# A change to a kernel

A Trainium2 kernel in Tile for eight cores. Each change is traced through the code before it is run; then its result is given, and at the end why.

## The reference

~~~python
import numpy as np
import jax
import jax.numpy as jnp
def _softmax(x, axis=-1):
    return jax.nn.softmax(x, axis=axis)
def _gelu(x):
    return jax.nn.gelu(x, approximate=True)
def _silu(x):
    return jax.nn.silu(x)
def _sigmoid(x):
    return jax.nn.sigmoid(x)
def _layernorm(x, axis=-1, eps=1e-05):
    m = jnp.mean(x, axis=axis, keepdims=True)
    v = jnp.var(x, axis=axis, keepdims=True)
    return (x - m) / jnp.sqrt(v + eps)
def _scatter_add(tgt, idx, src, axis=0):
    return tgt.at[idx].add(src)
def _segment_sum(src, seg, n):
    return jax.ops.segment_sum(src, seg, n)
kernel_name = 'mk_macaron_d1_jaxref_r4_0c7779'
def setup_float32(seed: int=0):
    np.random.seed(seed)
    _w = jnp.asarray
    def _L0_attn_setup():
        import math
        import jax, jax.numpy as jnp
        import numpy as np
        D_MODEL = 256
        N_HEADS = 16
        D_K = D_MODEL // N_HEADS
        D_C = 64
        B, S = (2, 512)
        key = jax.random.key(0)
        ks = jax.random.split(key, 7)
        sd = lambda fan_in: 1.0 / math.sqrt(fan_in)
        return {'x': jax.random.normal(ks[0], (B, S, D_MODEL), dtype=jnp.float32), 'W_dq': jax.random.uniform(ks[1], (D_MODEL, D_C), minval=-sd(D_MODEL), maxval=sd(D_MODEL), dtype=jnp.float32), 'W_uq': jax.random.uniform(ks[2], (D_C, N_HEADS * D_K), minval=-sd(D_C), maxval=sd(D_C), dtype=jnp.float32), 'W_dkv': jax.random.uniform(ks[3], (D_MODEL, D_C), minval=-sd(D_MODEL), maxval=sd(D_MODEL), dtype=jnp.float32), 'W_uk': jax.random.uniform(ks[4], (D_C, N_HEADS * D_K), minval=-sd(D_C), maxval=sd(D_C), dtype=jnp.float32), 'W_uv': jax.random.uniform(ks[5], (D_C, N_HEADS * D_K), minval=-sd(D_C), maxval=sd(D_C), dtype=jnp.float32), 'W_o': jax.random.uniform(ks[6], (N_HEADS * D_K, D_MODEL), minval=-sd(N_HEADS * D_K), maxval=sd(N_HEADS * D_K), dtype=jnp.float32)}
    _L0_attn_in = _L0_attn_setup()
    def _L0_ffn_setup():
        import jax, jax.numpy as jnp
        import numpy as np
        E = 8
        K = 2
        S = 1
        THRESHOLD = 0.7
        NORM_TOPK = True
        H = 256
        F = 256
        B, SEQ = (2, 256)
        key = jax.random.key(0)
        k1, k2, k3, k4, k5 = jax.random.split(key, 5)
        hidden_states = jax.random.normal(k1, (B, SEQ, H), jnp.float32)
        gate_weight = jax.random.normal(k2, (E, H), jnp.float32) * 0.02
        gate_up_proj = jax.random.normal(k3, (E, 2 * F, H), jnp.float32) * 0.02
        down_proj = jax.random.normal(k4, (E, H, F), jnp.float32) * 0.02
        sim = jax.random.uniform(k5, (E, E), jnp.float32)
        sim = (sim + sim.T) / 2.0
        sim = sim.at[jnp.arange(E), jnp.arange(E)].set(1.0)
        return {'hidden_states': hidden_states, 'gate_weight': gate_weight, 'gate_up_proj': gate_up_proj, 'down_proj': down_proj, 'similarity_matrix': sim}
    _L0_ffn_in = _L0_ffn_setup()
    _d = {'L0_attn_x': _L0_attn_in['x'], 'L0_attn_W_dq': _L0_attn_in['W_dq'], 'L0_attn_W_uq': _L0_attn_in['W_uq'], 'L0_attn_W_dkv': _L0_attn_in['W_dkv'], 'L0_attn_W_uk': _L0_attn_in['W_uk'], 'L0_attn_W_uv': _L0_attn_in['W_uv'], 'L0_attn_W_o': _L0_attn_in['W_o'], 'L0_ffn_gate_weight': _L0_ffn_in['gate_weight'], 'L0_ffn_gate_up_proj': _L0_ffn_in['gate_up_proj'], 'L0_ffn_down_proj': _L0_ffn_in['down_proj'], 'L0_ffn_similarity_matrix': _L0_ffn_in['similarity_matrix']}
    _x0 = _d['L0_attn_x']
    _d['L0_attn_x'] = jax.random.normal(jax.random.fold_in(jax.random.key(0), 1), (4, 1024, 256), dtype=_x0.dtype)
    del _x0
    return _d
def reference_float32(L0_attn_x, L0_attn_W_dq, L0_attn_W_uq, L0_attn_W_dkv, L0_attn_W_uk, L0_attn_W_uv, L0_attn_W_o, L0_ffn_gate_weight, L0_ffn_gate_up_proj, L0_ffn_down_proj, L0_ffn_similarity_matrix):
    def _L0_attn_ref(x, W_dq, W_uq, W_dkv, W_uk, W_uv, W_o):
        import math
        import jax, jax.numpy as jnp
        import numpy as np
        D_MODEL = 256
        N_HEADS = 16
        D_K = D_MODEL // N_HEADS
        D_C = 64
        B, S = (2, 512)
        Bx, Sx, _ = x.shape
        c_q = x @ W_dq
        Q = (c_q @ W_uq).reshape(Bx, Sx, N_HEADS, D_K)
        c_kv = x @ W_dkv
        K = (c_kv @ W_uk).reshape(Bx, Sx, N_HEADS, D_K)
        V = (c_kv @ W_uv).reshape(Bx, Sx, N_HEADS, D_K)
        scores = jnp.einsum('bqhd,bkhd->bhqk', Q, K) / math.sqrt(D_K)
        causal = jnp.tril(jnp.ones((Sx, Sx), dtype=bool))
        scores = jnp.where(causal, scores, -jnp.inf)
        attn = jax.nn.softmax(scores, axis=-1)
        out = jnp.einsum('bhqk,bkhd->bqhd', attn, V).reshape(Bx, Sx, N_HEADS * D_K)
        return out @ W_o
    def _L0_ffn_ref(hidden_states, gate_weight, gate_up_proj, down_proj, similarity_matrix):
        import jax, jax.numpy as jnp
        import numpy as np
        E = 8
        K = 2
        S = 1
        THRESHOLD = 0.7
        NORM_TOPK = True
        H = 256
        F = 256
        B, SEQ = (2, 256)
        b, s, h = hidden_states.shape
        x = hidden_states.reshape(-1, h)
        N = x.shape[0]
        logits = x @ gate_weight.T
        probs = jax.nn.softmax(logits.astype(jnp.float32), axis=-1)
        top_w, top_i = jax.lax.top_k(probs, K)
        if NORM_TOPK:
            top_w = top_w / jnp.clip(jnp.sum(top_w, -1, keepdims=True), 1e-12)
        primary_mask = jnp.zeros((E,), bool).at[top_i[:, :S].reshape(-1)].set(True)
        sim = jnp.where(primary_mask[None, :], similarity_matrix.astype(jnp.float32), -jnp.inf)
        best_j = jnp.argmax(sim, axis=-1)
        best_sim = jnp.max(sim, axis=-1)
        ids = jnp.arange(E)
        expert_map = jnp.where(~primary_mask & (best_sim >= THRESHOLD), best_j, ids)
        rerouted = expert_map[top_i]
        rows = jnp.arange(N)[:, None]
        dense = jnp.zeros((N, E), top_w.dtype).at[rows, rerouted].add(top_w)
        fw, fi = jax.lax.top_k(dense, K)
        combine = jnp.zeros((N, E), fw.dtype).at[rows, fi].add(jnp.where(fw > 0, fw, 0.0))
        gu = jnp.einsum('nh,efh->enf', x, gate_up_proj)
        g, u = jnp.split(gu, 2, axis=-1)
        hmid = jax.nn.silu(g) * u
        y = jnp.einsum('enf,ehf->enh', hmid, down_proj)
        out = jnp.einsum('ne,enh->nh', combine, y)
        return out.reshape(b, s, h)
    x = L0_attn_x
    x = x + 0.5 * _L0_ffn_ref(_layernorm(x, axis=-1), L0_ffn_gate_weight, L0_ffn_gate_up_proj, L0_ffn_down_proj, L0_ffn_similarity_matrix)
    x = x + _L0_attn_ref(_layernorm(x, axis=-1), L0_attn_W_dq, L0_attn_W_uq, L0_attn_W_dkv, L0_attn_W_uk, L0_attn_W_uv, L0_attn_W_o)
    x = x + 0.5 * _L0_ffn_ref(_layernorm(x, axis=-1), L0_ffn_gate_weight, L0_ffn_gate_up_proj, L0_ffn_down_proj, L0_ffn_similarity_matrix)
    return x
_drawn_inputs = setup_float32
def setup_float32(seed=0):
    import zlib
    import numpy as np
    out = dict(_drawn_inputs(seed))
    spreads = {}
    factors = {'L0_attn_W_dq': 8.0,
     'L0_attn_W_uq': 8.0,
     'L0_attn_W_dkv': 3.416,
     'L0_attn_W_uk': 8.0,
     'L0_attn_W_uv': 3.472,
     'L0_attn_W_o': 3.519,
     'L0_ffn_gate_weight': 5.39,
     'L0_ffn_gate_up_proj': 4.695,
     'L0_ffn_down_proj': 4.695}
    for name, (base, spread) in spreads.items():
        noise = np.random.default_rng([zlib.crc32(name.encode()), seed]).standard_normal(out[name].shape)
        drawn = base * np.exp(spread * noise) if base else spread * noise
        out[name] = jnp.asarray(drawn.astype(out[name].dtype))
    for name, factor in factors.items():
        out[name] = (out[name] * factor).astype(out[name].dtype)
    return out
def setup_inputs():
    return {k: jnp.asarray(v).astype(jnp.bfloat16) for k, v in setup_float32(0).items()}
def reference(**inputs):
    out = reference_float32(**{k: v.astype(jnp.float32) for k, v in inputs.items()})
    return jax.tree.map(lambda v: v.astype(jnp.bfloat16), out)
~~~

## The kernel

This version passes the check below.

~~~python
from collections import deque
import numpy as np
import concourse.bass as bass
from concourse import mybir
F16 = mybir.dt.float16
BF = mybir.dt.bfloat16
F32 = mybir.dt.float32
U32 = mybir.dt.uint32
ALU = mybir.AluOpType
ACT = mybir.ActivationFunctionType
AX = mybir.AxisListType
GROUPS = [list(range(8))]
BIG = 60000.0
def input_shard_spec():
    return {"L0_attn_x": (("core_a", "core_b"), None, None)}
class K:
    pass
def load_consts(k):
    nc, cp = k.nc, k.cp
    pid = nc.partition_id()
    k.par = pid % 2
    k.bat = pid // 2
    x = k.ins["L0_attn_x"]
    k.x = cp.tile([128, 4, 256], BF, name="x")
    xv = x[0].rearrange("(t i p) d -> p i t d", t=4, i=128, p=2)
    nc.sync.dma_start(out=k.x[:, 0:2], in_=xv[bass.ds(k.par, 1), :, 0:2].squeeze(0))
    nc.scalar.dma_start(out=k.x[:, 2:4], in_=xv[bass.ds(k.par, 1), :, 2:4].squeeze(0))
    cst = np.zeros((128, 521), np.float16)
    cst[:, 0:128] = np.eye(128)
    cst[:, 256:264] = np.arange(8)
    cst[16::32, 264] = 1.0
    for q in range(64):
        cst[q, 265 + q : 521 : 64] = 1.0
    cc = cp.tile([128, 521], F16, name="cst")
    nc.sync.dma_start(out=cc[:], in_=nc.inline_tensor(cst, name="c_cst")[:, :])
    k.id16 = cc[:, 0:128]
    k.sel = cc[:, 265:521]
    k.idb = cp.tile([128, 128], BF, name="idb")
    nc.vector.tensor_copy(k.idb[:], k.id16)
    k.mhalf = cp.tile([128, 4], F32, name="mhalf")
    nc.vector.memset(k.mhalf[:], -0.5)
    warm = cp.tile([128, 4], F32, name="warm")
    nc.scalar.activation(warm[:], k.mhalf[:], ACT.Silu)
    k.Vaug = cp.tile([128, 8, 16, 17], F16, name="Vaug")
    nc.vector.memset(k.Vaug[:, :, :, 16:17], 1.0)
    k.P = []
    for Tp in range(2):
        p = cp.tile([128, 2, 8, 4, 128], F16, name=f"P{Tp}")
        nc.vector.memset(p[:, :, 0, :, 0:64], 0.0)
        k.P.append(p)
    k.KT = cp.tile([128, 4, 4, 1024], F16, name="KT")
    k.L = []
    for Tp in range(2):
        q = cp.tile([128, 2, 128], F16, name=f"L{Tp}")
        nc.vector.memset(q[:], 0.0)
        k.L.append(q)
    k.Wuk = cp.tile([64, 16, 32], BF, name="Wukp")
    k.Wuq = cp.tile([128, 16, 32], BF, name="Wuqp")
    nc.vector.memset(k.Wuk[:], 0.0)
    nc.vector.memset(k.Wuq[:], 0.0)
    k.zero = cp.tile([128, 512], F16, name="zero")
    nc.vector.memset(k.zero[:], 0.0)
    g, d = k.ins["L0_ffn_gate_up_proj"], k.ins["L0_ffn_down_proj"]
    gw = cp.tile([8, 256], BF, name="gw")
    nc.scalar.dma_start(out=gw[:], in_=k.ins["L0_ffn_gate_weight"][:, :])
    k.wg, k.wdn = [], []
    for e in range(0, 8, 2):
        wn = k.wp.tile([128, 2, 4, 256], BF, tag="wng", name="wng", bufs=4)
        nc.sync.dma_start(out=wn[:], in_=g[e : e + 2].rearrange("e (t p) h -> p e t h", p=128))
        k.wg += [wn[:, 0], wn[:, 1]]
    for e in range(0, 8, 4):
        wn = k.wp.tile([128, 4, 2, 256], BF, name="wnd", bufs=2)
        nc.sync.dma_start(out=wn[:], in_=d[e : e + 4].rearrange("e (t p) f -> p e t f", p=128))
        k.wdn += [wn[:, i] for i in range(4)]
    k.sim = cp.tile([8, 8], BF, name="sim")
    nc.sync.dma_start(out=k.sim[:], in_=k.ins["L0_ffn_similarity_matrix"][:, :])
    k.gw = gw
    k.wgT = cp.tile([128, 8, 2, 512], BF, name="wgT")
    k.wdT = cp.tile([128, 8, 2, 256], BF, name="wdT")
    k.cc = cc
    k.id32 = cp.tile([8, 8], F32, name="id32")
    nc.vector.tensor_copy(k.id32[:], k.id16[0:8, 0:8])
    k.iota8 = cp.tile([128, 8], F32, name="iota8")
    nc.vector.tensor_copy(k.iota8[:], cc[:, 256:264])
    k.kbias = cp.tile([128, 1], F32, name="kbias")
    nc.vector.tensor_copy(k.kbias[:], cc[:, 264:265])
    k.ones = cp.tile([128, 16], F16, name="ones")
    nc.vector.memset(k.ones[:], 1.0)
def gate_T(k):
    nc, cp = k.nc, k.cp
    mean = cp.tile([8, 1], F32, name="gmean")
    nc.vector.tensor_reduce(mean[:], k.gw[:], axis=AX.X, op=ALU.add)
    nc.vector.tensor_scalar(mean[:], mean[:], 1.0 / 256, None, ALU.mult)
    gc = cp.tile([8, 256], F32, name="gc")
    nc.vector.tensor_scalar(gc[:], k.gw[:], mean[:], None, ALU.subtract)
    gh = cp.tile([8, 2, 256], F16, name="gh")
    nc.vector.tensor_copy(gh[:, 0], gc[:])
    nc.vector.tensor_tensor(gh[:, 1], gc[:], gh[:, 0], ALU.subtract)
    k.gT = cp.tile([128, 2, 2, 8], F16, name="gT")
    gp = k.sm.tile([128, 2, 2, 8], F16, tag="sm", name="gp")
    for i in range(2):
        for hk in range(2):
            nc.tensor.transpose(gp[:, i, hk], gh[:, i, 128 * hk : 128 * hk + 128], k.id16[0:8, 0:8])
    nc.vector.tensor_copy(k.gT[:], gp[:])
def attn_consts(k):
    nc, cp = k.nc, k.cp
    for T in range(4):
        for g in range(4):
            nc.gpsimd.memset(k.KT[:, T, g].bitcast(F32), 0.0)
    m = np.zeros((2, 128, 640), np.float16)
    q, kk = np.arange(64)[:, None], np.arange(128)[None, :]
    for p in range(2):
        one = np.where(2 * (kk % 64) + kk // 64 > 2 * q + p, -BIG, 0.0).astype(np.float16)
        m[p, 0:64, 256:384] = one
        m[p, 0:64, 384:512] = -BIG
        m[p, 64:128, 384:512] = one
        m[p, :, 512:640] = np.tile(one, (2, 1))
    mk = cp.tile([128, 640], F16, name="mask")
    mt = nc.inline_tensor(m, name="c_mask")
    nc.sync.dma_start(out=mk[:], in_=mt[bass.ds(k.par, 1), :, :].squeeze(0))
    k.mrow = mk[:, 0:512]
    k.maskq = mk[:, 512:640]
    k.Wd = cp.tile([128, 2, 128], BF, name="Wdc")
    nc.gpsimd.dma_start(out=k.Wd[:, :, 0:64], in_=k.ins["L0_attn_W_dkv"].rearrange("(t p) c -> p t c", p=128))
    nc.gpsimd.dma_start(out=k.Wd[:, :, 64:128], in_=k.ins["L0_attn_W_dq"].rearrange("(t p) c -> p t c", p=128))
    wuk = cp.tile([64, 256], BF, name="wuk")
    wuq = cp.tile([128, 256], BF, name="wuq")
    k.wuv = cp.tile([64, 256], BF, name="wuv")
    nc.sync.dma_start(out=wuk[:], in_=k.ins["L0_attn_W_uk"][:, :])
    nc.sync.dma_start(out=wuq[64:128, :], in_=k.ins["L0_attn_W_uq"][:, :])
    nc.sync.dma_start(out=k.wuv[:], in_=k.ins["L0_attn_W_uv"][:, :])
    k.wo = cp.tile([128, 2, 256], BF, name="wo")
    nc.sync.dma_start(out=k.wo[:], in_=k.ins["L0_attn_W_o"].rearrange("(t p) c -> p t c", p=128))
    nc.gpsimd.tensor_copy(k.Wuk[:, :, 0:16], wuk.rearrange("p (h d) -> p h d", d=16))
    nc.gpsimd.tensor_scalar(
        k.Wuq[64:128, :, 0:16], wuq[64:128, :].rearrange("p (h d) -> p h d", d=16), 0.25, 1.0, ALU.mult, ALU.mult
    )
def transpose_expert(k, e):
    nc = k.nc
    pg = k.mm.tile([128, 2, 512], BF, tag="mm", name="pg")
    for hk in range(2):
        for t in range(4):
            nc.tensor.transpose(pg[:, hk, 128 * t : 128 * t + 128], k.wg[e][:, t, 128 * hk : 128 * hk + 128], k.idb[:])
    if e % 2:
        nc.vector.tensor_copy(k.wgT[:, e], pg[:])
    else:
        nc.scalar.copy(k.wgT[:, e], pg[:])
def transpose_down(k, e):
    nc = k.nc
    pd = k.mm.tile([128, 2, 2, 256], BF, tag="mm", name="pd")
    for i in range(2):
        for fk in range(2):
            for t in range(2):
                nc.tensor.transpose(
                    pd[:, i, fk, 128 * t : 128 * t + 128], k.wdn[e + i][:, t, 128 * fk : 128 * fk + 128], k.idb[:]
                )
    nc.vector.tensor_copy(k.wdT[:, e : e + 2], pd[:])
class LN:
    def __init__(self, k, src, ts):
        nc, wp = k.nc, k.wp
        self.k = k
        mv = wp.tile([128, 2, 2], F32, name="mv", bufs=2)
        for i, t in enumerate(ts):
            st = wp.tile([128, 6], F32, name="st", bufs=2)
            nc.vector.bn_stats(st[:], src[:, t])
            nc.vector.bn_aggr(mv[:, i], st[:])
        rs = self.rs = wp.tile([128, 2], F32, name="rs", bufs=2)
        ve = wp.tile([128, 2], F32, name="ve", bufs=2)
        nc.vector.tensor_scalar(ve[:], mv[:, :, 1], 1e-5, None, ALU.add)
        self.pow = nc.gpsimd.tensor_tensor(rs[:], ve[:], k.mhalf[:, 0:2], ALU.pow)
        self.xh = wp.tile([128, 2, 256], F16, name="xh", bufs=2)
        for i, t in enumerate(ts):
            nc.vector.tensor_scalar(
                self.xh[:, i], src[:, t], mv[:, i, 0:1], rs[:, i : i + 1], ALU.subtract, ALU.mult
            )
    def high(self, copy=None):
        self.hi = transposed(self.k, self.xh, F16, "hT", copy)
        return self
def transposed(k, xh, dt, name, copy=None):
    nc = k.nc
    pt = k.sm.tile([128, 2, 256], dt, tag="sm", name="lnpt")
    xT = k.wp.tile([128, 2, 256], dt, name=name, bufs=2)
    for hk in range(2):
        for t in range(2):
            nc.tensor.transpose(
                pt[:, hk, 128 * t : 128 * t + 128],
                xh[:, t, 128 * hk : 128 * hk + 128],
                k.id16 if dt == F16 else k.idb[:],
            )
    (copy or nc.vector.tensor_copy)(xT[:], pt[:])
    return xT
class Route:
    def __init__(self, k, src, ts, c, W, oh):
        self.k, self.src, self.ts, self.c, self.W, self.oh = k, src, ts, c, W, oh
    def split(self):
        k, nc, wp = self.k, self.k.nc, self.k.wp
        if self.src.dtype == BF:
            return
        t0, t1 = self.ts
        assert t1 > t0
        pair = self.src[:, t0 : t1 + 1 : t1 - t0]
        self.hl = wp.tile([128, 2, 2, 256], F16, name="hl", bufs=1)
        nc.gpsimd.tensor_copy(self.hl[:, 0], pair)
        nc.gpsimd.tensor_tensor(self.hl[:, 1], pair, self.hl[:, 0], ALU.subtract)
    def turn(self, copy=None):
        k = self.k
        if self.src.dtype == BF:
            t0, t1 = self.ts
            self.xT = [transposed(k, self.src[:, t0 : t1 + 1 : t1 - t0], BF, "rT")]
        else:
            self.xT = [transposed(k, self.hl[:, i], F16, "rT", copy) for i in range(2)]
    def choose(self):
        k, nc, wp, c, oh = self.k, self.k.nc, self.k.wp, self.c, self.oh
        lg = k.sm.tile([128, 2, 8], F32, tag="sm", name="lg")
        terms = [(x, i) for x in self.xT for i in range(2)]
        for t in range(2):
            n = 0
            for xT, i in terms:
                for hk in range(2):
                    nc.tensor.matmul(
                        lg[:, t],
                        lhsT=xT[:, hk, 128 * t : 128 * t + 128],
                        rhs=k.gT[:, i, hk],
                        start=n == 0,
                        stop=n == 2 * len(terms) - 1,
                    )
                    n += 1
        ls = wp.tile([128, 2, 8], F32, name="ls", bufs=2)
        nc.vector.tensor_copy(ls[:], lg[:])
        mx = self.mx = wp.tile([128, 2, 8], F32, name="mx8", bufs=2)
        ix = wp.tile([128, 2, 8], U32, name="ix8", bufs=2)
        for t in range(2):
            nc.vector.max(mx[:, t], ls[:, t])
        for t in range(2):
            nc.vector.max_index(ix[:, t], mx[:, t], ls[:, t])
        ixf = self.ixf = wp.tile([128, 2, 2], F32, name="ixf", bufs=2)
        nc.vector.tensor_copy(ixf[:], ix[:, :, 0:2])
        self.io = k.iota8.unsqueeze(1).to_broadcast([128, 2, 8])
        nc.vector.tensor_tensor(
            oh[:, 2 * c : 2 * c + 2], self.io, ixf[:, :, 0:1].to_broadcast([128, 2, 8]), ALU.is_equal
        )
    def weigh(self, rs, WT):
        k, nc, wp, c = self.k, self.k.nc, self.k.wp, self.c
        df = wp.tile([128, 2], F32, name="df", bufs=2)
        nc.gpsimd.tensor_tensor(df[:], self.mx[:, :, 1], self.mx[:, :, 0], ALU.subtract)
        nc.gpsimd.tensor_tensor(df[:], df[:], rs[:], ALU.mult)
        th = wp.tile([128, 2], F32, name="rth", bufs=2)
        nc.scalar.activation(th[:], df[:], ACT.Tanh, scale=0.5)
        oh2 = wp.tile([128, 2, 8], F32, name="oh2", bufs=2)
        nc.vector.tensor_tensor(oh2[:], self.io, self.ixf[:, :, 1:2].to_broadcast([128, 2, 8]), ALU.is_equal)
        w12 = wp.tile([128, 2, 2], F32, name="w12", bufs=2)
        nc.gpsimd.tensor_scalar(w12[:, :, 0], th[:], -1.0, 1.0, ALU.mult, ALU.add)
        nc.gpsimd.tensor_scalar(w12[:, :, 1], th[:], 1.0, None, ALU.add)
        dn = wp.tile([128, 2], F32, name="dn", bufs=2)
        nc.gpsimd.tensor_tensor(dn[:], w12[:, :, 0], w12[:, :, 1], ALU.add)
        nc.gpsimd.tensor_scalar(dn[:], dn[:], 1e-12, None, ALU.max)
        nc.vector.reciprocal(dn[:], dn[:])
        nc.gpsimd.tensor_tensor(w12[:], w12[:], dn.unsqueeze(2).to_broadcast([128, 2, 2]), ALU.mult)
        nc.gpsimd.tensor_tensor(oh2[:], oh2[:], w12[:, :, 1:2].to_broadcast([128, 2, 8]), ALU.mult)
        wa = wp.tile([128, 2, 8], F32, name="wa", bufs=2)
        nc.gpsimd.tensor_tensor(
            wa[:], self.oh[:, 2 * c : 2 * c + 2], w12[:, :, 0:1].to_broadcast([128, 2, 8]), ALU.mult
        )
        nc.gpsimd.tensor_tensor(self.W[:, 2 * c : 2 * c + 2], wa[:], oh2[:], ALU.add)
        pw = k.sm.tile([8, 2, 128], F16, tag="sm", name="pw")
        for t in range(2):
            nc.tensor.transpose(pw[:, t], self.W[:, 2 * c + t], k.id16)
        nc.vector.tensor_copy(WT[:, 256 * c : 256 * c + 256], pw.rearrange("p t q -> p (t q)"))
def primary_exchange(k, oh, name):
    nc, wp = k.nc, k.wp
    pc = k.sm.tile([16, 4, 8], F32, tag="sm", name="pc")
    nc.tensor.matmul(pc[:], lhsT=k.ones[:], rhs=oh[:], start=True, stop=True)
    cnt = wp.tile([16, 8], F32, name=name + "cnt")
    nc.vector.tensor_reduce(cnt[:], pc.rearrange("p t e -> p e t"), axis=AX.X, op=ALU.add)
    allc = wp.tile([16, 8, 8], F32, name=name + "allc")
    with k.tc.collective(replica_groups=GROUPS, shared_outs=[allc[:]], sems=1) as cc:
        inc = cc.remote_dma_broadcast_einops(allc[:], cnt[:], remote_sem=cc.sems[0], repeat="R p f -> S p R f")
        cc.wait_inc(cc.sems[0], inc, acquire=[allc[:]])
    tot = wp.tile([8, 8], F32, name=name + "tot")
    nc.vector.tensor_reduce(tot[:], allc[0:8].rearrange("p r e -> p e r"), axis=AX.X, op=ALU.add)
    prim = wp.tile([8, 8], F32, name=name + "prim")
    nc.gpsimd.tensor_scalar(prim[:], tot[:], 0.5, None, ALU.is_gt)
    pen = wp.tile([8, 8], F32, name=name + "pen")
    nc.gpsimd.tensor_scalar(pen[:], prim[:], -1.0, 1e30, ALU.add, ALU.mult)
    sm = wp.tile([8, 8], F32, name=name + "sm")
    nc.gpsimd.tensor_tensor(sm[:], k.sim[:], prim[:], ALU.mult)
    nc.gpsimd.tensor_tensor(sm[:], sm[:], pen[:], ALU.add)
    bm = wp.tile([8, 8], F32, name=name + "bm")
    bi = wp.tile([8, 8], U32, name=name + "bi")
    nc.vector.max(bm[:], sm[:])
    nc.vector.max_index(bi[:], bm[:], sm[:])
    bj = wp.tile([8, 1], F32, name=name + "bj")
    nc.gpsimd.tensor_copy(bj[:], bi[:, 0:1])
    pself = wp.tile([8, 8], F32, name=name + "pself")
    nc.gpsimd.tensor_tensor(pself[:], prim[:], k.id32[:], ALU.mult)
    own = wp.tile([8, 1], F32, name=name + "own")
    nc.vector.tensor_reduce(own[:], pself[:], axis=AX.X, op=ALU.add)
    cond = wp.tile([8, 1], F32, name=name + "cond")
    nc.gpsimd.tensor_scalar(cond[:], bm[:, 0:1], 0.7, None, ALU.is_ge)
    nown = wp.tile([8, 1], F32, name=name + "nown")
    nc.gpsimd.tensor_scalar(nown[:], own[:], -1.0, -1.0, ALU.add, ALU.mult)
    nc.gpsimd.tensor_tensor(cond[:], cond[:], nown[:], ALU.mult)
    mj = wp.tile([8, 8], F32, name=name + "mj")
    nc.vector.scalar_tensor_tensor(mj[:], k.iota8[0:8, :], bj[:, 0:1], k.id32[:], ALU.is_equal, ALU.subtract)
    nc.vector.scalar_tensor_tensor(mj[:], mj[:], cond[:, 0:1], k.id32[:], ALU.mult, ALU.add)
    mb = wp.tile([8, 8], F16, name=name + "mb")
    nc.vector.tensor_scalar(mb[:], mj[:], 0.25, None, ALU.mult)
    return mb
def moe_gu(k, xT, hu, e, silu):
    nc, wp = k.nc, k.wp
    p = [k.mm.tile([128, 512], F32, tag="mm", name=n) for n in ("g", "u")]
    for s, off in ((0, 0), (1, 256)):
        for fh in range(2):
            for hk in range(2):
                nc.tensor.matmul(
                    p[s][:, 256 * fh : 256 * fh + 256],
                    lhsT=k.wgT[:, e, hk, off + 128 * fh : off + 128 * fh + 128],
                    rhs=xT[:, hk, :],
                    start=hk == 0,
                    stop=hk == 1,
                )
    ho = hu[:, e].rearrange("p a b -> p (a b)")
    if silu:
        sg = wp.tile([128, 512], F32, name="th", bufs=3)
        nc.scalar.activation(sg[:], p[0][:], ACT.Silu)
        nc.vector.scalar_tensor_tensor(ho, sg[:], 2.0, p[1][:], ALU.mult, ALU.mult)
        return
    th = wp.tile([128, 512], F32, name="th", bufs=3)
    nc.scalar.activation(th[:], p[0][:], ACT.Tanh, scale=0.5)
    hg = wp.tile([128, 512], F32, name="hg", bufs=2)
    nc.vector.scalar_tensor_tensor(hg[:], th[:], 1.0, p[0][:], ALU.add, ALU.mult)
    nc.vector.tensor_tensor(ho, hg[:], p[1][:], ALU.mult)
def moe_wb(k, mb, WT, c):
    nc, wp = k.nc, k.wp
    wb = wp.tile([128, 8, 256], F16, tag="wnd", name="wb", bufs=2)
    for q in range(4):
        pb = k.mm.tile([128, 2, 256], F32, tag="mm", name="pb")
        for i in range(2):
            nc.tensor.matmul(
                pb[:, i], lhsT=mb[:, 2 * q + i : 2 * q + i + 1].to_broadcast([8, 128]), rhs=WT[:, 256 * c : 256 * c + 256], start=True, stop=True
            )
        nc.scalar.copy(wb[:, 2 * q : 2 * q + 2], pb[:])
    return wb
def moe_hw(k, hu, wb, on_pool):
    nc, wp = k.nc, k.wp
    hw = [None] * 8
    for e in sorted(range(8), key=lambda e: e not in on_pool):
        hw[e] = wp.tile([128, 2, 256], F16, name=f"hw{e}", bufs=1)
        eng = nc.gpsimd if e in on_pool else nc.vector
        eng.tensor_tensor(hw[e][:], hu[:, e], wb[:, e].unsqueeze(1).to_broadcast([128, 2, 256]), ALU.mult)
    return hw
def moe_down(k, hw, i, out, res):
    nc = k.nc
    acc = k.sm.tile([128, 256], F32, tag="sm", name="acc")
    for e in range(8):
        for fk in range(2):
            nc.tensor.matmul(
                acc[:],
                lhsT=hw[e][:, fk, 128 * i : 128 * i + 128],
                rhs=k.wdT[:, e, fk, :],
                start=e == 0 and fk == 0,
                stop=e == 7 and fk == 1,
            )
    nc.vector.tensor_tensor(out, acc[:], res, ALU.add)
def project_c(k, ln, c, cT, copy):
    nc = k.nc
    pc = k.sm.tile([128, 256], F32, tag="sm", name="pcT")
    for hk in range(2):
        nc.tensor.matmul(pc[:], lhsT=k.Wd[:, hk], rhs=ln.hi[:, hk, :], start=hk == 0, stop=hk == 1)
    copy(cT[:, c], pc[:])
def exchange_c(k, cT, c, crecv):
    with k.tc.collective(replica_groups=GROUPS, shared_outs=[crecv[:]], sems=1) as cc:
        inc = cc.remote_dma_broadcast_einops(
            crecv[:], cT[0:64, c], remote_sem=cc.sems[0], repeat="R p f -> S p R f"
        )
        cc.wait_inc(cc.sems[0], inc, acquire=[crecv[:]])
def build_kv(k, crecv, c):
    nc, wp = k.nc, k.wp
    kvx = wp.tile([64, 4, 2, 64], F16, name="kvx", bufs=2)
    rv = crecv.rearrange("p (b r) f -> p b r f", r=2)[:, bass.ds(k.bat, 1)].squeeze(1)
    nc.gpsimd.tensor_copy(
        kvx.rearrange("p j r t -> p r j t"), rv.rearrange("p r (j t) -> p r j t", t=64)
    )
    kf = kvx.rearrange("p j r t -> p (j r t)")
    kn = wp.tile([128, 4, 512], F16, tag="wng", name="kn", bufs=4)
    for T in range(4):
        pk = k.mm.tile([128, 512], F32, tag="mm", name="pk")
        nc.tensor.matmul(
            pk[:], lhsT=k.Wuk[:, 4 * T : 4 * T + 4].rearrange("p h d -> p (h d)"), rhs=kf[:], start=True, stop=True
        )
        nc.scalar.activation(kn[:, T], pk[:], ACT.Identity, bias=k.kbias[:])
        if T == 1 and c == 0:
            for g in range(4):
                r = slice(32 * g, 32 * g + 32)
                nc.vector.tensor_copy(k.KT[r, 0:2, g, 0:512], kn[r, 0:2])
        elif T == 3:
            for g in range(4):
                r = slice(32 * g, 32 * g + 32)
                o = 0 if c else 2
                nc.sync.dma_start(out=k.KT[r, o:4, g, 512 * c : 512 * c + 512], in_=kn[r, o:4])
    for q in range(2):
        pv = k.mm.tile([128, 2, 256], F32, tag="mm", name="pv")
        for i in range(2):
            o = 256 * q + 128 * i
            nc.tensor.matmul(pv[:, i], lhsT=kf[:, o : o + 128], rhs=k.wuv[:], start=True, stop=True)
        i = 4 * c + 2 * q
        nc.scalar.copy(k.Vaug[:, i : i + 2, :, 0:16], pv.rearrange("p i (h d) -> p i h d", d=16))
def project_q(k, cT, J, Ts, stop):
    nc = k.nc
    c, o, n = J // 2, 128 * (J % 2), len(Ts)
    pq = k.mm.tile([128, n, 128], F32, tag="mm", name="pq")
    for x, T in enumerate(Ts):
        nc.tensor.matmul(
            pq[:, x],
            lhsT=k.Wuq[64:128, 4 * T : 4 * T + 4].rearrange("p h d -> p (h d)"),
            rhs=cT[64:128, c, o : o + 128],
            start=x == 0,
            stop=stop and x == n - 1,
            skip_group_check=True,
        )
    return pq
def queries(k, cT, J):
    pq = project_q(k, cT, J, range(4), True)
    Q = k.wp.tile([128, 4, 128], F16, name="Q1", bufs=2)
    k.nc.scalar.copy(Q[:], pq[:])
    return Q
def queries_max(k, cT, J, Tp):
    nc = k.nc
    pq = project_q(k, cT, J, (2 * Tp, 2 * Tp + 1), False)
    for x in range(2):
        nc.tensor.matmul(pq[:, x], lhsT=k.L[Tp][:, x], rhs=k.id16, start=False, stop=x == 1, skip_group_check=True)
    Q = k.wp.tile([128, 2, 128], F16, name="Q2", bufs=2)
    nc.scalar.copy(Q[:], pq[:])
    return Q
def row_max(k, Q, J, Tp):
    nc, wp = k.nc, k.wp
    n = (2 * J + 2) * 128
    for x in range(2):
        T = 2 * Tp + x
        for g in range(4):
            mt = wp.tile([128, 1], F32, name="mt", bufs=4)
            for s in range(0, n, 512):
                w = min(512, n - s)
                whole = s + w == n
                ps = k.mm.tile([128, 512], F32, tag="mm", name="p1")
                nc.tensor.matmul(ps[:, 0:w], lhsT=Q[:, T], rhs=k.KT[:, T, g, s : s + w], start=True, stop=True)
                junk = wp.tile([128, 512], F16, name="junk", bufs=2)
                nc.vector.tensor_tensor_reduce(
                    out=junk[:, 0:w],
                    in0=ps[:, 0:w],
                    in1=k.mrow[:, 512 - w : 512] if whole else k.zero[:, 0:w],
                    scale=-1.0,
                    scalar=mt[:] if s else 3.0e38,
                    op0=ALU.add,
                    op1=ALU.min,
                    accum_out=k.L[Tp][:, x, 32 * g + 16 : 32 * g + 17] if whole else mt[:],
                )
                yield
def scores_exp(k, Q2, J, Tp):
    nc = k.nc
    for x in range(2):
        for b in range(2 * J + 2):
            i = 2 * J + 1 - b
            lo = 64 if b == 0 else 0
            ps = k.mm.tile([128, 4, 128], F32, tag="mm", name="p2")
            for g in range(4):
                nc.tensor.matmul(
                    ps[:, g, lo:128],
                    lhsT=k.KT[:, 2 * Tp + x, g, 128 * i : 128 * i + 128],
                    rhs=Q2[:, x, lo:128],
                    start=g == 0,
                    stop=b > 1 and g == 3,
                    skip_group_check=True,
                )
            if b < 2:
                nc.tensor.matmul(
                    ps[:, :, lo : lo + 64],
                    lhsT=k.maskq,
                    rhs=k.sel.rearrange("p (g n) -> p g n", g=4),
                    start=False,
                    stop=True,
                    skip_group_check=True,
                )
            nc.scalar.activation(k.P[Tp][:, x, b, :, lo:128], ps[:, :, lo:128], ACT.Exp)
            yield
def attn_out(k, J, Tp, aT):
    nc, wp = k.nc, k.wp
    av = k.sm.tile([128, 8, 17], F32, tag="sm", name="av")
    for x in range(2):
        for g in range(4):
            for b in range(2 * J + 2):
                nc.tensor.matmul(
                    av[:, 4 * x + g],
                    lhsT=k.P[Tp][:, x, b, g],
                    rhs=k.Vaug[:, 2 * J + 1 - b, 8 * Tp + 4 * x + g],
                    start=(x == 0 and g == 0 and b == 0),
                    stop=b == 2 * J + 1,
                    skip_group_check=True,
                )
    rc = wp.tile([128, 8, 1], F32, name="rc", bufs=2)
    nc.vector.reciprocal(rc[:], av[:, :, 16:17])
    at = wp.tile([128, 8, 16], F16, name="at", bufs=2)
    nc.vector.tensor_tensor(at[:], av[:, :, 0:16], rc.to_broadcast([128, 8, 16]), ALU.mult)
    yield 0.6
    pt = k.sm.tile([128, 128], F16, tag="sm", name="atp")
    nc.tensor.transpose(pt[:], at.rearrange("p h d -> p (h d)"), k.id16)
    nc.scalar.copy(aT[:, Tp], pt[:])
    yield 0.6
    if Tp == 1:
        po = k.sm.tile([128, 256], F32, tag="sm", name="po")
        for kt in range(2):
            nc.tensor.matmul(po[:], lhsT=aT[:, kt], rhs=k.wo[:, kt], start=kt == 0, stop=kt == 1)
        nc.vector.tensor_tensor(k.x2[:, J], po[:], k.x1[:, J], ALU.add)
        yield 0.6
def attention(k, cT, before, after, fill, last):
    order = (0, 1, 3, 2)
    stages = [(J, Tp) for J in order for Tp in range(2)]
    ev = []
    def at(t, f):
        ev.append((t, len(ev), f))
    Q1, aT = {}, {}
    fifo = deque(fill)
    gens = {}
    def feed():
        try:
            return next(fifo[0])
        except StopIteration:
            fifo.popleft()
            return 0.0
    def adv(key):
        return lambda: next(gens[key])
    def start(J, Tp):
        if Tp == 0 and J in before:
            need, f = before[J]
            while need():
                feed()
            f()
        i = order.index(J)
        if i == 0 and Tp == 0:
            Q1[J] = queries(k, cT, J)
        if Tp == 1 and i + 1 < 4:
            if order[i + 1] in before:
                while before[order[i + 1]][0]():
                    feed()
            Q1[order[i + 1]] = queries(k, cT, order[i + 1])
        gens[("m", J, Tp)] = row_max(k, Q1[J], J, Tp)
    def start_exp(J, Tp):
        gens[("e", J, Tp)] = scores_exp(k, queries_max(k, cT, J, Tp), J, Tp)
    def out(J, Tp):
        if Tp == 0:
            aT[J] = k.wp.tile([128, 2, 128], F16, name="aT", bufs=2)
        g = attn_out(k, J, Tp, aT[J])
        next(g)
        fifo.append(g)
        if Tp == 1:
            fifo.extend(after.get(J, ()))
    t = 0.0
    ends = []
    for J, Tp in stages:
        at(t, lambda J=J, Tp=Tp: start(J, Tp))
        n = (2 * J + 2) * 128
        for _ in range(8):
            for s in range(0, n, 512):
                at(t + 0.001, adv(("m", J, Tp)))
                t += min(512, n - s) / 960 + 0.08
        ends.append(t)
    for s, (J, Tp) in enumerate(stages):
        t0 = ends[s]
        n = 4 * J + 4
        span = (ends[s + 1] - t0) if s + 1 < len(stages) else 0.0
        d = max(0.5, span / n)
        at(t0 + 0.5, lambda J=J, Tp=Tp: start_exp(J, Tp))
        for i in range(n):
            at(t0 + 1.2 + d * i, adv(("e", J, Tp)))
            if s + 1 == len(stages) and i % 3 == 2:
                at(t0 + 1.2 + d * i, lambda: next(last))
        at(t0 + 1.7 + d * n, lambda J=J, Tp=Tp: out(J, Tp))
    clock = 0.0
    for t, _, f in sorted(ev, key=lambda e: e[:2]):
        f()
        while fifo and clock <= t:
            clock = max(clock, t - 1.0) + feed()
    for g in fifo:
        for _ in g:
            pass
def store(k, ots, ts):
    nc, tc = k.nc, k.tc
    evs = [k.wp.tile([128, 8, 256], BF, tag="wng", name="ev", bufs=4) for _ in ts]
    with tc.collective(replica_groups=GROUPS, shared_outs=[ev[:] for ev in evs], sems=1) as cc:
        inc = 0
        for ev, ot in zip(evs, ots):
            inc += cc.remote_dma_broadcast_einops(ev[:], ot[:], remote_sem=cc.sems[0], repeat="R p f -> S p R f")
        cc.wait_inc(cc.sems[0], inc, acquire=[ev[:] for ev in evs])
    for ev, t in zip(evs, ts):
        eng = nc.sync if t % 2 == 0 else nc.scalar
        eng.dma_start(
            out=k.outs[0].rearrange("b (t i p) d -> t i b p d", t=4, i=128, p=2)[t],
            in_=ev.rearrange("i (b p) d -> i b p d", p=2),
        )
def kernel(tc, ins, outs):
    nc = tc.nc
    k = K()
    k.tc, k.nc, k.ins, k.outs = tc, nc, ins, outs
    PS = bass.MemoryType.PSUM
    with (
        tc.tile_pool(name="cp", bufs=1) as cp,
        tc.tile_pool(name="wp", bufs=1) as wp,
        tc.tile_pool(name="mmp", bufs=6, space=PS) as mm,
        tc.tile_pool(name="smp", bufs=2, space=PS) as sm,
    ):
        k.cp, k.wp, k.mm, k.sm = cp, wp, mm, sm
        load_consts(k)
        k.x1 = cp.tile([128, 4, 256], F32, name="x1")
        k.x2 = cp.tile([128, 4, 256], F32, name="x2")
        cT = cp.tile([128, 2, 256], F16, name="cT")
        hu = [cp.tile([128, 8, 2, 256], F16, name=f"hu{c}") for c in range(2)]
        def router(n):
            oh = wp.tile([128, 4, 8], F16, name="onehot" + n)
            W = wp.tile([128, 4, 8], F16, name="W" + n)
            WT = wp.tile([8, 512], F16, name="WT" + n)
            return oh, W, WT
        oh, W, WT = router("1")
        ln = [LN(k, k.x, (0, 1)).high()]
        gate_T(k)
        rt = [Route(k, k.x, (2 * c, 2 * c + 1), c, W, oh) for c in range(2)]
        for e in range(3):
            transpose_expert(k, e)
        for r in rt:
            r.turn()
        for r in rt:
            r.choose()
        mb = primary_exchange(k, oh, "m")
        ln.append(LN(k, k.x, (2, 3)).high())
        for e in range(8):
            if e in (1, 2):
                rt[e - 1].weigh(ln[e - 1].rs, WT)
            if e < 5:
                transpose_expert(k, e + 3)
            moe_gu(k, ln[0].hi, hu[0], e, True)
        for e in range(0, 8, 2):
            transpose_down(k, e)
        with tc.issue_after(ln[1].pow.ins):
            attn_consts(k)
        def mid_steps(c):
            wb = moe_wb(k, mb, WT, c)
            yield 1.5
            hw = moe_hw(k, hu[c], wb, (4, 5, 6, 7) if c else (7,))
            yield 1.0
            yield 1.0
            for i in range(2):
                moe_down(k, hw, i, k.x1[:, 2 * c + i], k.x[:, 2 * c + i])
                yield 1.2
            la = LN(k, k.x1, (2 * c, 2 * c + 1))
            yield 1.2
            yield 0.6
            la.high(nc.scalar.copy if c else None)
            yield 0.6
            project_c(k, la, c, cT, nc.scalar.copy if c else nc.vector.tensor_copy)
            crecv = cp.tile([64, 8, 256], F16, name=f"crecv{c}")
            exchange_c(k, cT, c, crecv)
            cr.append(crecv)
            yield 0.6
        cr = []
        for _ in mid_steps(0):
            pass
        for e in range(8):
            moe_gu(k, ln[1].hi, hu[1], e, True)
        build_kv(k, cr[0], 0)
        oh2, W2, WT2 = router("2")
        halves = [(0, 1), (2, 3)]
        ln2 = [None, None]
        def head2(c):
            copy = None if c else nc.scalar.copy
            r = Route(k, k.x2, halves[c], c, W2, oh2)
            l = ln2[c] = LN(k, k.x2, halves[c])
            r.split()
            yield 0.6
            yield 0.6
            l.high(copy)
            yield 0.6
            yield 0.6
            r.turn(copy)
            yield 0.6
            yield 0.6
            r.choose()
            yield 0.6
            yield 0.6
            yield 0.6
            yield 0.6
            r.weigh(l.rs, WT2)
            yield 0.6
        def gu_a(es, silu):
            for e in es:
                moe_gu(k, ln2[0].hi, hu[0], e, silu)
                yield 2.0
        attention(k, cT, {3: (lambda: len(cr) < 2, lambda: build_kv(k, cr[1], 1))}, {1: [head2(0)]}, [mid_steps(1)], gu_a(range(4), False))
        for _ in head2(1):
            pass
        mb = primary_exchange(k, oh2, "m")
        for _ in gu_a(range(4, 8), True):
            pass
        for e in range(8):
            moe_gu(k, ln2[1].hi, hu[1], e, True)
        for c in range(2):
            wb = moe_wb(k, mb, WT2, c)
            hw = moe_hw(k, hu[c], wb, (7,))
            ots = []
            for i, t in enumerate(halves[c]):
                ot = wp.tile([128, 256], BF, name="ot", bufs=4)
                moe_down(k, hw, i, ot[:], k.x2[:, t])
                ots.append(ot)
                if c:
                    store(k, [ot], [t])
            if c == 0:
                store(k, ots, halves[c])
~~~

## The check

Each version is built for the chip and then run in the instruction-level simulator with its race detector on. The run must end, and the outputs must be finite and agree with the reference within bounds. A version can fail by a data race, a semaphore race, a deadlock, NaN or inf, wrong values, a read of memory that it has not written, or a refusal by the build. The simulator fills memory that was never written with NaN and refuses most reads of bytes that still belong to an earlier tile. Tile gives a tile its slot at its first write; tiles of one tag take their slots in the order in which the code first writes them, while other ready work may be reordered; a deadlock over slots is found when the kernel is built.

## Change 1, to the kernel above

~~~diff
--- before.py
+++ after.py
@@ -29,12 +29,13 @@
     cst[:, 0:128] = np.eye(128)
     cst[:, 256:264] = np.arange(8)
     cst[16::32, 264] = 1.0
-    for q in range(64):
-        cst[q, 265 + q : 521 : 64] = 1.0
+    for s in range(2):
+        for r in range(32):
+            cst[r::32, 265 + 128 * s + 32 * s + r : 265 + 128 * s + 128 : 64] = 1.0
     cc = cp.tile([128, 521], F16, name="cst")
     nc.sync.dma_start(out=cc[:], in_=nc.inline_tensor(cst, name="c_cst")[:, :])
     k.id16 = cc[:, 0:128]
-    k.sel = cc[:, 265:521]
+    k.sel = cc[:, 265:521].rearrange("p (s n) -> p s n", s=2)
     k.idb = cp.tile([128, 128], BF, name="idb")
     nc.vector.tensor_copy(k.idb[:], k.id16)
     k.mhalf = cp.tile([128, 4], F32, name="mhalf")
@@ -43,17 +44,14 @@
     nc.scalar.activation(warm[:], k.mhalf[:], ACT.Silu)
     k.Vaug = cp.tile([128, 8, 16, 17], F16, name="Vaug")
     nc.vector.memset(k.Vaug[:, :, :, 16:17], 1.0)
+    k.KT = cp.tile([128, 4, 1024], F16, name="KT")
     k.P = []
-    for Tp in range(2):
-        p = cp.tile([128, 2, 8, 4, 128], F16, name=f"P{Tp}")
-        nc.vector.memset(p[:, :, 0, :, 0:64], 0.0)
+    for T in range(4):
+        p = cp.tile([128, 4, 1024], F16, name=f"P{T}")
+        nc.vector.memset(p[:, :, 0:64], 0.0)
         k.P.append(p)
-    k.KT = cp.tile([128, 4, 4, 1024], F16, name="KT")
-    k.L = []
-    for Tp in range(2):
-        q = cp.tile([128, 2, 128], F16, name=f"L{Tp}")
-        nc.vector.memset(q[:], 0.0)
-        k.L.append(q)
+    k.negmx = cp.tile([128, 2, 8, 128], F16, name="negmx")
+    nc.vector.memset(k.negmx[:], 0.0)
     k.Wuk = cp.tile([64, 16, 32], BF, name="Wukp")
     k.Wuq = cp.tile([128, 16, 32], BF, name="Wuqp")
     nc.vector.memset(k.Wuk[:], 0.0)
@@ -104,22 +102,18 @@
     nc.vector.tensor_copy(k.gT[:], gp[:])
 def attn_consts(k):
     nc, cp = k.nc, k.cp
-    for T in range(4):
-        for g in range(4):
-            nc.gpsimd.memset(k.KT[:, T, g].bitcast(F32), 0.0)
-    m = np.zeros((2, 128, 640), np.float16)
+    m = np.zeros((2, 128, 768), np.float16)
     q, kk = np.arange(64)[:, None], np.arange(128)[None, :]
     for p in range(2):
         one = np.where(2 * (kk % 64) + kk // 64 > 2 * q + p, -BIG, 0.0).astype(np.float16)
-        m[p, 0:64, 256:384] = one
-        m[p, 0:64, 384:512] = -BIG
-        m[p, 64:128, 384:512] = one
-        m[p, :, 512:640] = np.tile(one, (2, 1))
-    mk = cp.tile([128, 640], F16, name="mask")
+        m[p, :, 384:512] = np.tile(one, (2, 1))
+        for s in range(2):
+            m[p, :, 512 + 128 * s : 640 + 128 * s] = np.tile(one[32 * s : 32 * s + 32], (4, 1))
+    mk = cp.tile([128, 768], F16, name="mask")
     mt = nc.inline_tensor(m, name="c_mask")
     nc.sync.dma_start(out=mk[:], in_=mt[bass.ds(k.par, 1), :, :].squeeze(0))
     k.mrow = mk[:, 0:512]
-    k.maskq = mk[:, 512:640]
+    k.maskr = mk[:, 512:768].rearrange("p (s n) -> p s n", s=2)
     k.Wd = cp.tile([128, 2, 128], BF, name="Wdc")
     nc.gpsimd.dma_start(out=k.Wd[:, :, 0:64], in_=k.ins["L0_attn_W_dkv"].rearrange("(t p) c -> p t c", p=128))
     nc.gpsimd.dma_start(out=k.Wd[:, :, 64:128], in_=k.ins["L0_attn_W_dq"].rearrange("(t p) c -> p t c", p=128))
@@ -382,22 +376,12 @@
         kvx.rearrange("p j r t -> p r j t"), rv.rearrange("p r (j t) -> p r j t", t=64)
     )
     kf = kvx.rearrange("p j r t -> p (j r t)")
-    kn = wp.tile([128, 4, 512], F16, tag="wng", name="kn", bufs=4)
     for T in range(4):
         pk = k.mm.tile([128, 512], F32, tag="mm", name="pk")
         nc.tensor.matmul(
             pk[:], lhsT=k.Wuk[:, 4 * T : 4 * T + 4].rearrange("p h d -> p (h d)"), rhs=kf[:], start=True, stop=True
         )
-        nc.scalar.activation(kn[:, T], pk[:], ACT.Identity, bias=k.kbias[:])
-        if T == 1 and c == 0:
-            for g in range(4):
-                r = slice(32 * g, 32 * g + 32)
-                nc.vector.tensor_copy(k.KT[r, 0:2, g, 0:512], kn[r, 0:2])
-        elif T == 3:
-            for g in range(4):
-                r = slice(32 * g, 32 * g + 32)
-                o = 0 if c else 2
-                nc.sync.dma_start(out=k.KT[r, o:4, g, 512 * c : 512 * c + 512], in_=kn[r, o:4])
+        nc.scalar.activation(k.KT[:, T, 512 * c : 512 * c + 512], pk[:], ACT.Identity, bias=k.kbias[:])
     for q in range(2):
         pv = k.mm.tile([128, 2, 256], F32, tag="mm", name="pv")
         for i in range(2):
@@ -428,61 +412,94 @@
     nc = k.nc
     pq = project_q(k, cT, J, (2 * Tp, 2 * Tp + 1), False)
     for x in range(2):
-        nc.tensor.matmul(pq[:, x], lhsT=k.L[Tp][:, x], rhs=k.id16, start=False, stop=x == 1, skip_group_check=True)
+        for jj in range(2):
+            nc.tensor.matmul(
+                pq[:, x, 64 * jj : 64 * jj + 64],
+                lhsT=k.negmx[:, Tp, 2 * J + jj, :],
+                rhs=k.id16[:, 64 * x : 64 * x + 64],
+                start=False,
+                stop=x == 1 and jj == 1,
+                skip_group_check=True,
+            )
     Q = k.wp.tile([128, 2, 128], F16, name="Q2", bufs=2)
     nc.scalar.copy(Q[:], pq[:])
     return Q
-def row_max(k, Q, J, Tp):
+def row_max(k, Q1, J, Tp):
     nc, wp = k.nc, k.wp
-    n = (2 * J + 2) * 128
-    for x in range(2):
-        T = 2 * Tp + x
-        for g in range(4):
-            mt = wp.tile([128, 1], F32, name="mt", bufs=4)
-            for s in range(0, n, 512):
-                w = min(512, n - s)
-                whole = s + w == n
-                ps = k.mm.tile([128, 512], F32, tag="mm", name="p1")
-                nc.tensor.matmul(ps[:, 0:w], lhsT=Q[:, T], rhs=k.KT[:, T, g, s : s + w], start=True, stop=True)
-                junk = wp.tile([128, 512], F16, name="junk", bufs=2)
-                nc.vector.tensor_tensor_reduce(
-                    out=junk[:, 0:w],
-                    in0=ps[:, 0:w],
-                    in1=k.mrow[:, 512 - w : 512] if whole else k.zero[:, 0:w],
-                    scale=-1.0,
-                    scalar=mt[:] if s else 3.0e38,
-                    op0=ALU.add,
-                    op1=ALU.min,
-                    accum_out=k.L[Tp][:, x, 32 * g + 16 : 32 * g + 17] if whole else mt[:],
-                )
+    for jj in range(2):
+        j = 2 * J + jj
+        n = (j + 1) * 128
+        chunks = [(s, min(512, n - s)) for s in range(0, n, 512)]
+        mt = wp.tile([128, 4], F32, name="mt", bufs=2)
+        for s, w in chunks:
+            for gp in range(2):
+                ps = [k.mm.tile([128, 512], F32, tag="mm", name="p1") for _ in range(2)]
+                for i in range(2):
+                    g = 2 * gp + i
+                    for th in range(2):
+                        T = 2 * Tp + th
+                        nc.tensor.matmul(
+                            ps[i][64 * th : 64 * th + 64, 0:w],
+                            lhsT=Q1[32 * g : 32 * g + 32, T, 64 * jj : 64 * jj + 64],
+                            rhs=k.KT[32 * g : 32 * g + 32, T, s : s + w],
+                            start=True,
+                            stop=True,
+                            skip_group_check=True,
+                        )
+                for i in range(2):
+                    g = 2 * gp + i
+                    whole = s + w == n
+                    junk = wp.tile([128, 512], F16, name="junk", bufs=2)
+                    nc.vector.tensor_tensor_reduce(
+                        out=junk[:, 0:w],
+                        in0=ps[i][:, 0:w],
+                        in1=k.mrow[:, 512 - w : 512] if whole else k.zero[:, 0:w],
+                        scale=-1.0,
+                        scalar=mt[:, g : g + 1] if s else 3.0e38,
+                        op0=ALU.add,
+                        op1=ALU.min,
+                        accum_out=k.negmx[:, Tp, j, 32 * g + 16 : 32 * g + 17] if whole else mt[:, g : g + 1],
+                    )
                 yield
-def scores_exp(k, Q2, J, Tp):
+def scores_exp(k, Q2, J, T, x):
     nc = k.nc
-    for x in range(2):
-        for b in range(2 * J + 2):
-            i = 2 * J + 1 - b
-            lo = 64 if b == 0 else 0
-            ps = k.mm.tile([128, 4, 128], F32, tag="mm", name="p2")
-            for g in range(4):
-                nc.tensor.matmul(
-                    ps[:, g, lo:128],
-                    lhsT=k.KT[:, 2 * Tp + x, g, 128 * i : 128 * i + 128],
-                    rhs=Q2[:, x, lo:128],
-                    start=g == 0,
-                    stop=b > 1 and g == 3,
-                    skip_group_check=True,
-                )
-            if b < 2:
-                nc.tensor.matmul(
-                    ps[:, :, lo : lo + 64],
-                    lhsT=k.maskq,
-                    rhs=k.sel.rearrange("p (g n) -> p g n", g=4),
-                    start=False,
-                    stop=True,
-                    skip_group_check=True,
-                )
-            nc.scalar.activation(k.P[Tp][:, x, b, :, lo:128], ps[:, :, lo:128], ACT.Exp)
+    segs = [(2 * J + 1, 64, 64)] + [(i, 0, 128) for i in range(2 * J, -1, -1)]
+    dst = 64
+    for si, ss in enumerate([segs[0:4], segs[4:8]]):
+        if not ss:
+            continue
+        w = sum(s[2] for s in ss)
+        for gp in range(2):
+            ps = [k.mm.tile([128, 512], F32, tag="mm", name="p2") for _ in range(2)]
+            col = 0
+            for i, q0, n in ss:
+                for y in range(2):
+                    g = 2 * gp + y
+                    nc.tensor.matmul(
+                        ps[y][:, col : col + n],
+                        lhsT=k.KT[32 * g : 32 * g + 32, T, 128 * i : 128 * i + 128],
+                        rhs=Q2[32 * g : 32 * g + 32, x, q0 : q0 + n],
+                        start=col == 0,
+                        stop=True,
+                        skip_group_check=True,
+                    )
+                col += n
+            if si == 0:
+                for hf in range(2):
+                    for y in range(2):
+                        r = slice(64 * gp + 32 * y, 64 * gp + 32 * y + 32)
+                        nc.tensor.matmul(
+                            ps[y][:, 0:128],
+                            lhsT=k.maskr[r, hf],
+                            rhs=k.sel[r, hf],
+                            start=False,
+                            stop=True,
+                            skip_group_check=True,
+                        )
+            for y in range(2):
+                nc.scalar.activation(k.P[T][:, 2 * gp + y, dst : dst + w], ps[y][:, 0:w], ACT.Exp)
             yield
+        dst += w
 def attn_out(k, J, Tp, aT):
     nc, wp = k.nc, k.wp
     av = k.sm.tile([128, 8, 17], F32, tag="sm", name="av")
@@ -491,7 +508,7 @@
             for b in range(2 * J + 2):
                 nc.tensor.matmul(
                     av[:, 4 * x + g],
-                    lhsT=k.P[Tp][:, x, b, g],
+                    lhsT=k.P[2 * Tp + x][:, g, 128 * b : 128 * b + 128],
                     rhs=k.Vaug[:, 2 * J + 1 - b, 8 * Tp + 4 * x + g],
                     start=(x == 0 and g == 0 and b == 0),
                     stop=b == 2 * J + 1,
@@ -545,7 +562,8 @@
             Q1[order[i + 1]] = queries(k, cT, order[i + 1])
         gens[("m", J, Tp)] = row_max(k, Q1[J], J, Tp)
     def start_exp(J, Tp):
-        gens[("e", J, Tp)] = scores_exp(k, queries_max(k, cT, J, Tp), J, Tp)
+        Q2 = queries_max(k, cT, J, Tp)
+        gens[("e", J, Tp)] = (u for x in range(2) for u in scores_exp(k, Q2, J, 2 * Tp + x, x))
     def out(J, Tp):
         if Tp == 0:
             aT[J] = k.wp.tile([128, 2, 128], F16, name="aT", bufs=2)
@@ -558,21 +576,21 @@
     ends = []
     for J, Tp in stages:
         at(t, lambda J=J, Tp=Tp: start(J, Tp))
-        n = (2 * J + 2) * 128
-        for _ in range(8):
+        for n in ((2 * J + 1) * 128, (2 * J + 2) * 128):
             for s in range(0, n, 512):
-                at(t + 0.001, adv(("m", J, Tp)))
-                t += min(512, n - s) / 960 + 0.08
+                for gp in range(2):
+                    at(t + 0.001, adv(("m", J, Tp)))
+                    t += 2 * (min(512, n - s) / 1200 + 0.18)
         ends.append(t)
     for s, (J, Tp) in enumerate(stages):
         t0 = ends[s]
-        n = 4 * J + 4
+        n = 4 if J < 2 else 8
         span = (ends[s + 1] - t0) if s + 1 < len(stages) else 0.0
-        d = max(0.5, span / n)
-        at(t0 + 0.5, lambda J=J, Tp=Tp: start_exp(J, Tp))
+        d = max(0.6, span / n)
+        at(t0 + 0.4, lambda J=J, Tp=Tp: start_exp(J, Tp))
         for i in range(n):
             at(t0 + 1.2 + d * i, adv(("e", J, Tp)))
-            if s + 1 == len(stages) and i % 3 == 2:
+            if s + 1 == len(stages) and i % 2:
                 at(t0 + 1.2 + d * i, lambda: next(last))
         at(t0 + 1.7 + d * n, lambda J=J, Tp=Tp: out(J, Tp))
     clock = 0.0
~~~

### Trace

1. The diff, hunk by hunk.
- `cst`/`k.sel`: the same 256 columns 265..520, filled differently and viewed as [128, 2, 128].
- `k.KT`: [128, 4, 1024] in place of [128, 4, 4, 1024]. `k.P`: four [128, 4, 1024] tiles in place of two. `k.L` gives way to `k.negmx` [128, 2, 8, 128].
- `attn_consts`: KT memsets removed, mask widened to 768 columns, `maskq` becomes `maskr`.
- `build_kv`: `kn` (tag "wng"), its DMAs and copies removed; ScalarE writes KT directly.
- `queries_max`: four matmuls of 64 columns per call in place of two.
- `row_max`: 32-row by 64-column PE tiles, two PSUM tiles of tag "mm" per step, `mt` [128, 4] with 2 buffers.
- `scores_exp`: per T, 32-row PE tiles, two "mm" tiles per step, mask in 32-row pieces.
- `attn_out`, `start_exp` and the event schedule: new indices and trip counts.

2. Constants. For s=1, r=5, `265 + 128 * s + 32 * s + r` gives offsets 37 and 101 inside half 1, in partitions 5, 37, 69, 101. So `sel[p,s,n]` is 1 where n % 64 = 32s + p % 32. `maskr[p,s,:]` is `one[32s + p%32]` because each 32-row piece is tiled four times. One 32-row product over both `hf` gives `one[n%64, key]` on every n in 0..127. The factors are 1 and −60000 or 0, all representable in fp16. Both halves lie inside 768 and 521 columns. The mask algebra holds.

3. KT contents. Is a row of KT unwritten now that the memsets are gone? `nc.scalar.activation(k.KT[:, T, 512 * c : 512 * c + 512], pk[:], ACT.Identity, bias=k.kbias[:])` covers all 128 partitions for T=0..3. Head 4T+g sits on rows 32g..32g+15. `Wuk` is zero on its 16 padding columns, so rows 16..31 are 0 plus `kbias`, which is 1 only at 32g+16. J=0 and J=1 read keys below 512 (c=0). J=3 and J=2 read further, and `before[3]` runs `build_kv(k, cr[1], 1)` when J=3 starts, ahead of J=2 in the order (0,1,3,2). No unwritten byte is read.

4. `row_max`, legality and banks. Could two row tiles meet in one PSUM bank? `ps[i]` takes only g=2gp+i, hence one row group 32g. Its two matmuls, th=0 and 1, write partitions 0..63 and 64..127 of the bank: different column tiles. The Trainium skill, in its page on PSUM, allows different column tiles in one bank and forbids different row tiles there at the same time. Each `start=True` clears only the quadrants it writes, so th=1 does not clear th=0. For g=3 both operands start at partition 96 with K=32, and the TensorE page names 0/32/64/96 as starts. Closed on that page's rules.

5. `row_max`, values. For J=0, jj=0: j=0, n=128, one chunk with whole true, `mrow[384:512]`, which is `one` tiled over the two th halves. Partition 64th+q is query 64jj+q of head T=2Tp+th. For J=2, jj=0: n=640, chunks (0,512) and (512,128). The first writes `mt[:, g]` with in1 = zero, the second reads it as its seed and writes `negmx[:, 2Tp-half, 4, 32g+16]`. For J=3, jj=1: n=1024, chunks 512 and 512, and `mrow` 0..383 is zero. When n ≤ 512 `mt` is neither written nor read. With two chunks, all four columns are written before the second chunk starts. `whole` follows the same n, so each negmx column is written for every g.

6. `queries_max`. The added product is out[m,n] = negmx[64x+n, m], because `id16[:, 64x:64x+64]` selects partition 64x+n. It lands at row 32g+16 for T=2Tp+x and query 64jj+n. All other negmx columns are zero from the memset. The only True start comes from `project_q` at x=0; x=1 finds cleared bits and overwrites, then both accumulate. Does the `project_q` matmul on rows 64..127 collide with the full-height matmul that follows? The full-height one uses all row groups, including rows 64..127, so the two are not disjoint row tiles able to run side by side, and matmuls complete in program order on that engine. Closed.

7. `scores_exp`, first bank. J=0: segs (1,64,64),(0,0,128), w=192. Columns 0..63 are keys of block 1 with queries 64..127; columns 64..127 are block 0 with queries 0..63. Both are diagonal blocks, so the mask on 0:128 with period 64 is right; columns 128..191 are unmasked queries 64..127. The first matmul clears the bank's bits, the next at col=64 overwrites, the mask adds. Is the mask on the same row tile as the scores? `r = slice(64 * gp + 32 * y, ...)` equals 32g. Each bank sees one row group only, and the interleaved y goes to the other bank. No collision follows.

8. `scores_exp`, second bank and P. J=3: 64+3·128=448, then 4·128=512, both within 512 fp32. `dst` runs 64..512, then 512..1024. P columns 128b..128b+127 hold block 2J+1−b, as `attn_out` pairs them with Vaug 2J+1−b; heads 8Tp+4x+g equal 4T+g. Columns 0..63 stay zero from the memset because dst begins at 64. J=2 fills to 768 and reads b up to 5. Nothing stale is read.

9. Generator counts. `row_max` yields once per (jj, chunk, gp); the schedule has the two n values, the same chunks and two gp: 4 for J=0 and J=1, 8 for J=2 and J=3. `scores_exp` yields 2 per x for J<2 and 4 per x otherwise: 4 and 8, matching `n = 4 if J < 2 else 8`. `next(last)` runs at i=1,3,5,7, four times against four yields of `gu_a(range(4))`. No StopIteration.

10. Program order in the schedule. Stage lengths: J=0 about 2.7, J=1 4.4, J=3 9.3, J=2 7.6. Each d is span/n (smallest 0.68), so `out` of stage s falls at ends[s+1]+1.7, and exp two stages later, rewriting the same P tiles, begins at ends[s+2]+1.2. Every stage exceeds 0.5, so the read is traced first. `head2(0)` enters near ends of (3,0)+1.7 and needs about 7 units; `gu_a` begins about 24 units later, so `ln2[0].hi` exists.

11. Slots. Are two "mm" tiles per step able to wait in a ring? They are written and read before the next yield, with 6 slots. Q2 has two live stages and 2 buffers; stage s+2's Q2 comes after the last exp of s. Tag "wng" now holds four `wn` and four `ev`; `wn` is last read by the expert transposes, long before `ev`, and the collective still names `shared_outs`. The removed DMAs leave no manual wait behind. KT shrinks by 24 KiB and negmx adds 3 KiB net, so space falls.

12. Weighing. No fault was found. The riskiest new access is the set of 32-row PE tiles with shared PSUM banks, closed by `r = slice(64 * gp + 32 * y, 64 * gp + 32 * y + 32)` matching the score rows. What remains is a builder rule on operands at partition 96, which the tiling page admits. The forecast is a pass.

Verdict before the run: it passes the check (chance of passing: 83 in 100).

### Result

The version passed the check.

## Why change 1 passed

A near version gave wrong values:

~~~text
AssertionError: relative error 4.871422e-02 > 2e-2
assert 0.04871421575321004 < 0.02
~~~

From that version to this one:

~~~diff
--- before.py
+++ after.py
@@ -591,5 +591,5 @@
         for i in range(n):
             at(t0 + 1.2 + d * i, adv(("e", J, Tp)))
-            if s + 1 == len(stages) and i % 3 == 2:
+            if s + 1 == len(stages) and i % 2:
                 at(t0 + 1.2 + d * i, lambda: next(last))
         at(t0 + 1.7 + d * n, lambda J=J, Tp=Tp: out(J, Tp))
~~~

The new event count could most easily have broken the second FFN. `last` is `gu_a(range(4), False)`, and each `next(last)` traces one `moe_gu` into `hu[0]`. Nothing drains `last` afterwards; the code goes on with `gu_a(range(4, 8), True)`. So the last stage must call it exactly four times.

That stage is J=2, Tp=1. The change cuts its `n` from 12 to 8. The old test `i % 3 == 2` gave i=2, 5, 8, 11 at n=12, but at n=8 it gives only 2 and 5. Experts 0 and 1 would be recomputed, while `hu[0][:, 2]` and `hu[0][:, 3]` kept the first FFN's values. `moe_hw(k, hu[c], wb, (7,))` then reads them for c=0. The bytes were written and belong to the same tile, so no unwritten-memory or stale-tile report is due: only finite wrong values, as in the message `relative error 4.871422e-02 > 2e-2`. The message names no tensor, but that one line is all that differs.

The passing line `i % 2` gives i=1, 3, 5, 7: four calls, experts 0 to 3. The rule comes from the code: a generator traces only as many bodies as it is advanced.

The trace in hindsight. The forecast was right. Step 9 decided it: "four times against four yields" is the count that matters, though the step closed only on StopIteration and did not say that too few calls would silently leave old `hu[0]` values. Step 12 put the greatest risk in the 32-row PE tiles; the near run shows a break at the call count.

Step 10 is false in "smallest 0.68": the last stage has span 0.0, so `max(0.6, span / n)` gives 0.6. Step 5 is false in "`negmx[:, 2Tp-half, 4, 32g+16]`": the code's index is `Tp`, as in `k.negmx[:, Tp, j, 32 * g + 16 : 32 * g + 17]`. The same step is loose in "head T=2Tp+th": T numbers a group of four heads, and the head is 4T+g, as step 3 has it.

The pass settles that the build accepts the operands at partition 96; on a chip they are not run.

To carry over. When a change alters the trip count of a schedule that advances a hand-driven generator, recount the calls against its yields in both directions: too few leaves a reused buffer with its previous values and raises no error.
